# A change to a kernel

A Trainium2 kernel in raw Bass. Each change is traced through the code before it is run; then its result is given, and at the end why.

## The inputs

From the reference program:

~~~python
kernel_name = 'mk_audio_tower_d1_tok_audfeat512_r4_4256e5'
~~~

The reference program's inputs, by name, type and shape:

~~~text
x: float32 [128, 250, 21]
L0_tok_W: float32 [128, 336]
L0_tok_b: float32 [128]
L0_attn_B: float32 [128, 64]
L0_attn_Ct: float32 [128, 64]
L0_attn_D: float32 [128]
L0_attn_log_step: float32 [128]
L0_attn_p: complex64 [64]
L0_attn_q: complex64 [64]
L0_attn_lam: complex64 [64]
L0_ffn_Wq: float32 [128, 512]
L0_ffn_Wgate: float32 [128, 4]
L0_ffn_Wk: float32 [128, 512]
L0_ffn_Wv: float32 [128, 512]
L0_ffn_Wb: float32 [128, 8]
L0_ffn_Wa: float32 [128, 8]
L0_ffn_A_log: float32 [8]
L0_ffn_dt_bias: float32 [8]
L0_ffn_Wg: float32 [128, 512]
L0_ffn_o_norm_weight: float32 [64]
L0_ffn_Wo: float32 [512, 128]
~~~

## The kernel

This version passes the check below. Parts that the changes do not touch are left out, as marked.

~~~python
from contextlib import ExitStack
import numpy as np
import concourse.bass as bass
from concourse import mybir
ALU = mybir.AluOpType
ACT = mybir.ActivationFunctionType
AX = mybir.AxisListType
F32 = mybir.dt.float32
B = 128
T = 31
TP = 32
D = 128
NF = 21
STEPS = 250
KP = 4 * NF
NQ = 64
E = 4
H = 8
DK = 64
NC = H // 2
NS = 64
G = 4
NG = 8
DD = 4
ND = D // DD
SERIES = 8
def toks(i):
    return range(G * i, min(G * i + G, T))
# ... lines 29 to 64 left out
def pack(parts):
    at, n = {}, 0
    for k, v in parts.items():
        at[k] = (n, v.shape[1])
        n += v.shape[1]
    return at, np.ascontiguousarray(np.concatenate(list(parts.values()), axis=1))
def build(nc, xT, early, early_at, late, late_at, out):
    ctx = ExitStack()
    with ctx:
        def sb(name, shape):
            return ctx.enter_context(nc.sbuf_tensor(name, shape, F32))
        def sem(name):
            return ctx.enter_context(nc.semaphore(name))
        SY, SC = T * T, T * TP
        HEAD = E * (SY + SC)
# ... lines 80 to 82 left out
        vbuf = sb("vbuf", [128, 4096])
# ... lines 84 to 88 left out
        sq = sb("sq", [128, 4, 512])
# ... lines 90 to 99 left out
        nrm = sb("nrm", [128, 2, T])
        qnb = sb("qnb", [128, 2, TP])
        qn = sb("qn", [128, 2, TP])
        def late_(name, rows=128):
            a, n = late_at[name]
            return keep[0:rows, a:a + n]
        wproj = [late_("w%d" % i) for i in range(4)]
        wo = late_("wo").rearrange("p (c d) -> p c d", c=NC)
        AC = [(arena[:, n * HEAD:n * HEAD + E * SY].rearrange("p (e t s) -> p e t s", e=E, t=T),
               arena[:, n * HEAD + E * SY:(n + 1) * HEAD].rearrange("p (e t s) -> p e t s", e=E, t=T)) for n in range(2)]
        diag = [arena[:, n * HEAD:n * HEAD + E * SY].rearrange("p (e x) -> p e x", e=E)[:, :, 0:SY:T + 1] for n in range(2)]
        KQ = kqs[:, 0:2 * 32 * 2 * T].rearrange("p (r n x) -> p r n x", r=2, n=32)
        S1 = s1[:].rearrange("p (h b x) -> p h b x", h=2, b=TP)
        V = vbuf[:].rearrange("p (b c) -> p b c", b=TP)
        RS = vbuf[:].rearrange("p (j n) -> p j n", j=4)
        GT = gbuf[:].rearrange("p (j b t) -> p j b t", j=4, b=TP)
        GX = gbuf[:].rearrange("p (j n) -> p j n", j=4)
        KQB = kqct[:, 0:2 * T * TP].rearrange("p (x s) -> p x s", x=2 * T)
        kdiag = kqct[:, 0:T * (TP + 1):TP + 1]
        CT = kqct[:, 2 * T * TP:].rearrange("p (h b t) -> p h b t", h=2, b=TP)
        xs = arena[0:KP, 0:NQ * B].rearrange("p (q b) -> p q b", q=NQ)
# ... lines 121 to 123 left out
        def tenant(n):
            used[0] += n
            assert used[0] <= 2 * HEAD
            return arena[:, used[0] - n:used[0]]
        first = tenant(early.shape[1])
        def early_(name, rows=128):
            a, n = early_at[name]
            return first[0:rows, a:a + n]
# ... lines 132 to 141 left out
        Z = kqs[:, 0:T * D].rearrange("p (l d) -> p l d", l=T)
        RB = s1[:, 0:T * D].rearrange("p (l d) -> p l d", l=T)
        RC = vbuf[:, 0:T * D].rearrange("p (l d) -> p l d", l=T)
        RBC = gbuf[:, 0:T * D].rearrange("p (l d) -> p l d", l=T)
        toep = kqct[:, 0:ND * DD * T].rearrange("p (g c t) -> p g c t", g=ND, c=DD)
        ut = kqs[:].rearrange("p (g b) -> p g b", g=ND)
        rts = vbuf[:, 0:20 * TP].rearrange("p (c b) -> p c b", c=20)
        rt = vbuf[:, 640:640 + 20 * TP].rearrange("p (c t) -> p c t", c=20)
        scr = [vbuf[:, 1280 + 256 * n:1536 + 256 * n].rearrange("p (h t) -> p h t", h=H) for n in range(8)]
        cmp = vbuf[:, 3328:3840].rearrange("p (e f t) -> p e f t", e=E, f=E)
        psum = ctx.enter_context(nc.psum_tensor("psum", [128, 8, 512], F32))
        PA, PB, CP = (0, 1), (2, 3), 4
        early_in, late_in, out_done = sem("early_in"), sem("late_in"), sem("out_done")
        x_in = [sem("x_in%d" % n) for n in range(4)]
        step_done, z_done, zsq_done, den_done, ri_done = (sem(n) for n in ("step_done", "z_done", "zsq_done", "den_done", "ri_done"))
        rb_done, rc_done, rbc_done, wk_done = (sem(n) for n in ("rb_done", "rc_done", "rbc_done", "wk_done"))
        roots_done, at_done, atT_done, att_done = (sem(n) for n in ("roots_done", "at_done", "atT_done", "att_done"))
        taps_done, kt_done, shift_done, toep_done = (sem(n) for n in ("taps_done", "kt_done", "shift_done", "toep_done"))
        tok_done, tok_taken, var_done, sd_done, u_done = (sem(n) for n in ("tok_done", "tok_taken", "var_done", "sd_done", "u_done"))
        uT_done, uT_taken, conv_done, conv_taken = (sem(n) for n in ("uT_done", "uT_taken", "conv_done", "conv_taken"))
        hn_done, hnT_done, hnT_taken, pads_zero = (sem(n) for n in ("hn_done", "hnT_done", "hnT_taken", "pads_zero"))
        route_done, route_taken, pre_done, exp_done, routed = (sem(n) for n in ("route_done", "route_taken", "pre_done", "exp_done", "routed"))
        qk_done, qk_taken, sq_q, norm_done, norm_taken = (sem(n) for n in ("qk_done", "qk_taken", "sq_q", "norm_done", "norm_taken"))
        score_done, score_taken, kqb_done, nin_done, nrm_done = (sem(n) for n in ("score_done", "score_taken", "kqb_done", "nin_done", "nrm_done"))
        first_decay, prep_done, solved, summed, ct_done = (sem(n) for n in ("first_decay", "prep_done", "solved", "summed", "ct_done"))
        v_done, v_taken, g_done, g_taken = (sem(n) for n in ("v_done", "v_taken", "g_done", "g_taken"))
        core_done, core_sq, core_gated, ms_done, ms_taken = (sem(n) for n in ("core_done", "core_sq", "core_gated", "ms_done", "ms_taken"))
        rs_done, x_done, wo_ready, wo_done, h_done = (sem(n) for n in ("rs_done", "x_done", "wo_ready", "wo_done", "h_done"))
# ... lines 170 to 172 left out
        def groups():
            for a in range(0, T, 8):
                yield a, min(a + 8, T)
        def scale(tt, link):
            both = KQB[:, :, 0:T]
            rows = nrm[:].rearrange("p a t -> p (a t)").rearrange("p (x o) -> p x o", o=1).broadcast_to([128, 2 * T, T])
            cols = nrm[:, 0:1, :].broadcast_to([128, 2 * T, T])
            link(tt(both, both, rows, ALU.mult))
            link(tt(both, both, cols, ALU.mult))
        def products(tt, link, n):
            A, C = AC[n % 2]
            for a, z in groups():
                q = KQB[:, T + a:T + z, 0:z].rearrange("p (o t) s -> p o t s", o=1).broadcast_to([128, E, z - a, z])
                k = KQB[:, a:z, 0:z].rearrange("p (o t) s -> p o t s", o=1).broadcast_to([128, E, z - a, z])
                link(tt(C[:, :, a:z, 0:z], A[:, :, a:z, 0:z], q, ALU.mult))
                last = tt(A[:, :, a:z, 0:z], A[:, :, a:z, 0:z], k, ALU.mult)
                if z < T:
                    link(last)
            return last
        def total(tt, link, n):
            C = AC[n % 2][1]
# ... lines 194 to 203 left out
        def _(sp):
            rows = xT[0:62 * KP, :].rearrange("(q p) b -> p q b", p=KP)
            last = (STEPS - 1) * NF
            sp.dma_start(first, early).then_inc(early_in, 16)
            for n in range(3):
                sp.dma_start(xs[:, 16 * n:16 * n + 16, :], rows[:, 16 * n:16 * n + 16, :]).then_inc(x_in[n], 16)
            sp.dma_start(xs[:, 48:62, :], rows[:, 48:62, :]).then_inc(x_in[3], 16)
            sp.dma_start(xs[0:2 * NF, 62, :], xT[62 * KP:62 * KP + 2 * NF, :]).then_inc(x_in[3], 16)
            for q, p in ((62, 2), (62, 3), (63, 0), (63, 1), (63, 2), (63, 3)):
                sp.dma_start(xs[p * NF:(p + 1) * NF, q, :], xT[last:last + NF, :]).then_inc(x_in[3], 16)
            sp.dma_start(keep[:], late).then_inc(late_in, 16)
            for i in range(NG):
                sp.wait_ge(h_done, NG * (NC - 1) + i + 1)
                a, z = toks(i)[0], toks(i)[-1] + 1
                sp.dma_start(out[:, a:z, :], h[:, a:z, :]).then_inc(out_done, 16)
            sp.wait_ge(out_done, 16 * NG)
        @block.tensor
        def _(pe):
            mm = nc.tensor.matmul
            def den(i):
                if i == 0:
                    pe.wait_ge(early_in, 16)
                pe.wait_ge(zsq_done, i + 1)
                if i >= 2:
                    pe.wait_ge(ri_done, i - 1)
                a, n = toks(i)[0], len(toks(i))
                mm(psum[:, PB[i % 2], 0:n * D], early_("pair"), RB[:, a:a + n, :].rearrange("p l d -> p (l d)"),
                   start=True, stop=True).then_inc(den_done, 1)
            def tok(i):
                if i % 2 == 0:
                    pe.wait_ge(x_in[i // 2], 16 if i < 6 else 16 * 8)
                elif i < 7:
                    pe.wait_ge(x_in[i // 2 + 1], 16 if i < 5 else 16 * 8)
                if i >= 2:
                    pe.wait_ge(tok_taken, i - 1)
# ... lines 239 to 260 left out
            pe.wait_ge(at_done, 1)
            nc.tensor.transpose(psum[0:2 * T, CP + 1, 0:D], atc, early_("eye")).then_inc(atT_done, 1)
            pe.wait_ge(att_done, 1)
            mm(psum[0:T, CP + 1, D:2 * D], early_("dft", 2 * T), att[0:2 * T, :], start=True, stop=True).then_inc(taps_done, 1)
            def uT(i):
                if i == 0:
# ... lines 267 to 310 left out
            for b in range(TP):
                last = mm(psum[:, PB[b // 16], (b % 16) * 20:(b % 16) * 20 + 20], hnT[:, b].rearrange("p j t -> p (j t)"),
                          late_("wr"), start=True, stop=True, skip_group_check=True)
            last.then_inc(route_done, 1)
            def scores(c):
                if c == 0:
                    pe.wait_ge(route_taken, 2)
                elif c == 1:
                    pe.wait_ge(g_taken, 8)
                elif c == 2:
                    pe.wait_ge(qk_taken, 32)
                else:
                    pe.wait_ge(g_taken, 16)
                    pe.wait_ge(ms_taken, 8 * (c - 2))
                for g in range(5):
                    if g < 4:
                        for i in range(2):
                            for w in range(2):
                                n = 16 * c + 4 * g + 2 * i + w
                                if g or i:
                                    pe.wait_ge(qk_taken, n - 1)
                                b = 8 * g + 4 * i
                                mm(psum[:, PA[w], :], wproj[1 - w][:, c * 128:(c + 1) * 128],
                                   hnT[:, b:b + 4].rearrange("p b j t -> p (b j t)"), start=True, stop=True).then_inc(qk_done, 1)
                    if g:
                        n = 4 * c + g - 1
                        pe.wait_ge(sq_q, n + 1)
                        if g == 1 and c:
                            pe.wait_ge(norm_taken, c)
                            if c >= 2:
                                pe.wait_ge(core_gated, 2 * (c - 2))
                                pe.wait_ge(core_sq, 8 * (c - 2))
                        for i in range(8):
                            b = 8 * (g - 1) + i
                            k = 2 * ((g - 1) % 2) + i // 4
                            last = mm(psum[:, CP, 2 * b:2 * b + 2], sq[:, k, (i % 4) * 128:(i % 4 + 1) * 128],
                                      late_("head2"), start=True, stop=True, skip_group_check=True)
                        last.then_inc(norm_done, 1)
                        pe.wait_ge(qk_taken, 4 * (n + 1))
                        if g > 1:
                            pe.wait_ge(score_taken, n)
                        for i in range(8):
                            for j in range(4):
                                for hh in range(2):
                                    x = KQ[64 * hh:64 * hh + 64, (g - 1) % 2, 4 * i + j, :]
                                    last = mm(psum[32 * j:32 * j + 32, PB[hh], i * 2 * T:(i + 1) * 2 * T], x[:, 0:TP], x,
                                              start=True, stop=True, tile_position=(64 * hh, 32 * j), skip_group_check=True)
                        last.then_inc(score_done, 1)
            def values_gate(c):
                if c:
                    pe.wait_ge(h_done, NG * c)
                else:
                    pe.wait_ge(qk_taken, 16)
                for i in range(8):
                    if i:
                        pe.wait_ge(v_taken, 8 * c + i)
                    for m in range(4):
                        last = mm(psum[:, PA[0], m * 128:(m + 1) * 128], hnT[:, 4 * i + m].rearrange("p j t -> p (j t)"),
                                  wproj[2][:, c * 128:(c + 1) * 128], start=True, stop=True, skip_group_check=True)
                    last.then_inc(v_done, 1)
                    if i:
                        pe.wait_ge(g_taken, 8 * c + i)
                    mm(psum[:, PA[1], :], wproj[3][:, c * 128:(c + 1) * 128],
                       hnT[:, 4 * i:4 * i + 4].rearrange("p b j t -> p (b j t)"), start=True, stop=True).then_inc(g_done, 1)
            def core(c):
                pe.wait_ge(ct_done, 2 * c + 2)
                pe.wait_ge(v_taken, 8 * c + 8)
                pe.wait_ge(norm_taken, min(c + 3, NC))
                for r in range(2):
                    if r or c:
                        pe.wait_ge(core_gated, 2 * c + r)
                        pe.wait_ge(core_sq, 4 * (2 * c + r))
                    for i in range(16):
                        b = 16 * r + i
                        for hh in range(2):
                            for j in range(4):
                                last = mm(psum[64 * hh:64 * hh + 64, CP + j, i * TP:(i + 1) * TP],
                                          V[32 * j:32 * j + 32, b, 64 * hh:64 * hh + 64], CT[32 * j:32 * j + 32, hh, b, :],
                                          start=True, stop=True, tile_position=(32 * j, 64 * hh), skip_group_check=True)
                    last.then_inc(core_done, 1)
                pe.wait_ge(score_taken, 4 * min(c + 3, NC))
                for i in range(8):
                    pe.wait_ge(core_sq, 8 * c + i + 1)
                    if i >= 2:
                        pe.wait_ge(ms_taken, 8 * c + i - 1)
                    mm(psum[:, PB[i % 2], :], late_("headsum"), sq[:, i % 4, :], start=True, stop=True).then_inc(ms_done, 1)
                pe.wait_ge(x_done, 2 * c + 2)
                pe.wait_ge(wo_ready, 1)
                pe.wait_ge(qk_taken, 16 * min(c + 3, NC))
                pe.wait_ge(g_taken, 8 * c + 8)
                for i in range(NG):
                    if i >= 2:
                        pe.wait_ge(h_done, NG * c + i - 1)
                    for m, t in enumerate(toks(i)):
                        last = mm(psum[:, PA[i % 2], m * D:(m + 1) * D], GT[:, :, :, t].rearrange("p j b -> p (j b)"),
                                  wo[:, c, :], start=True, stop=True, skip_group_check=True)
                    last.then_inc(wo_done, 1)
            scores(0)
            values_gate(0)
            scores(1)
            scores(2)
            core(0)
            values_gate(1)
            scores(3)
            core(1)
            values_gate(2)
            core(2)
            values_gate(3)
            core(3)
        @block.scalar
        def _(act):
            steps = [0]
            def link(ins):
                steps[0] += 1
                ins.then_inc(act_step, 1)
                act.wait_ge(act_step, steps[0])
            f = nc.scalar.activation
            def log_and_exp():
                nc.scalar.preload_act_table_set("natural_log_exp_and_others")
            log_and_exp()
            act.wait_ge(early_in, 16)
            f(step, early_("lstep_row"), ACT.Exp).then_inc(step_done, 1)
            f(ws[:, 7:8], early_("lstep_col"), ACT.Exp).then_inc(step_done, 1)
            for i in range(NG):
                a, n = toks(i)[0], len(toks(i))
                act.wait_ge(z_done, i + 1)
                f(RB[:, a:a + n, :], Z[:, a:a + n, :], ACT.Square).then_inc(zsq_done, 1)
            def ln_root(k, i):
                a, z = toks(i)[0], toks(i)[-1] + 1
                act.wait_ge(var_done, NG * k + i + 1)
                link(f(lnv[:, a:z], ln2[:, a:z, 1], ACT.Ln, bias=early_("eps")))
                f(lnr[:, a:z], lnv[:, a:z], ACT.Exp, scale=-0.5).then_inc(sd_done, 1)
            def ln_apply(k, i, done):
                act.wait_ge(lnm_done, NG * k + i + 1)
                for t in toks(i)[2:]:
                    o = u[:, t, :] if k else u1[:, :, t, :]
                    x = h[:, t, :] if k else h[:, t, :].rearrange("p (g c) -> p g c", c=DD)
                    last = f(o, x, ACT.Identity, scale=lnr[:, t:t + 1], bias=lnm[:, t:t + 1])
                last.then_inc(done, 1)
            def inverse(i):
                a, n = toks(i)[0], len(toks(i))
                act.wait_ge(den_done, i + 1)
                r = RC[:, a:a + n, :]
                link(f(r, psum[:, PB[i % 2], 0:n * D].rearrange("p (l d) -> p l d", l=n), ACT.Ln))
                f(r, r, ACT.Exp, scale=-1.0).then_inc(rinv_done, 1)
            inverse(0)
            inverse(1)
# ... lines 458 to 464 left out
            for i in range(NG):
# ... lines 466 to 468 left out
                f(ut[0:DD * T, 4 * i:4 * i + 4, :], psum[0:DD * T, PB[i % 2], :].rearrange("p (g b) -> p g b", g=4),
                  ACT.Copy).then_inc(uT_taken, 1)
            for i in range(NG):
                ln_root(1, i)
# ... lines 473 to 475 left out
            for i in range(NG):
                a, n = toks(i)[0], len(toks(i))
                act.wait_ge(hnT_done, i + 1)
                f(hnT[:, :, :, a:a + n].rearrange("p b j t -> p t j b"),
                  psum[:, PA[i % 2], 0:n * D].rearrange("p (t j b) -> p t j b", t=n, j=4), ACT.Copy).then_inc(hnT_taken, 1)
            act.wait_ge(route_done, 1)
            for k in range(2):
                f(rts[:, :, 16 * k:16 * k + 16].rearrange("p c b -> p b c"),
                  psum[:, PB[k], 0:320].rearrange("p (b c) -> p b c", b=16), ACT.Copy).then_inc(route_taken, 1)
            act.wait_ge(pre_done, 1)
            f(scr[0][:, 0:4, :], scr[0][:, 0:4, :], ACT.Exp).then_inc(exp_done, 1)
            f(scr[1], rt[:, 4:12, :], ACT.Exp, scale=-1.0).then_inc(exp_done, 1)
            f(scr[2], scr[2], ACT.Exp).then_inc(exp_done, 1)
            f(late_("alog"), late_("alog"), ACT.Exp).then_inc(exp_done, 1)
            act.wait_ge(pre_done, 2)
            f(decay[:], decay[:], ACT.Exp).then_inc(exp_done, 1)
            def scores(c):
                for g in range(5):
                    if g < 4:
                        n = 4 * c + g
                        if n >= 2:
                            act.wait_ge(score_done, n - 1)
                            act.wait_ge(norm_done, n - 1)
                        for i in range(2):
                            for w in range(2):
                                act.wait_ge(qk_done, 4 * n + 2 * i + w + 1)
                                f(KQ[:, g % 2, 16 * i:16 * i + 16, w * T:(w + 1) * T],
                                  psum[:, PA[w], :].rearrange("p (n t) -> p n t", t=TP)[:, :, 0:T], ACT.Silu).then_inc(qk_taken, 1)
                            act.wait_ge(qk_taken, 4 * n + 2 * i + 2)
                            if n == 0:
                                act.wait_ge(pads_zero, 1)
                            if g == 0 and c >= 3 and i == 0:
                                act.wait_ge(ms_done, 8 * (c - 2))
                            last = f(sq[:, 2 * (g % 2) + i, :].rearrange("p (n t) -> p n t", t=TP)[:, :, 0:T],
                                     KQ[:, g % 2, 16 * i:16 * i + 16, T:2 * T], ACT.Square)
                        last.then_inc(sq_q, 1)
                    if g:
                        n = 4 * c + g - 1
                        if g == 1 and c:
                            act.wait_ge(kqb_done, 2 * c)
                        act.wait_ge(score_done, n + 1)
                        f(S1[:, :, 8 * (g - 1):8 * g, :].rearrange("p h b x -> p h (b x)"),
                          psum[:, PB[0]:PB[0] + 2, 0:16 * T], ACT.Copy).then_inc(score_taken, 1)
                if c:
                    act.wait_ge(kqb_done, 2 * c)
                f(qnb[:], psum[:, CP, 0:64].rearrange("p (b h) -> p h b", h=2), ACT.Copy).then_inc(norm_taken, 1)
            def norms(n):
                act.wait_ge(nin_done, n + 1)
                if n:
                    act.wait_ge(prep_done, n)
                log_and_exp()
                link(f(nin[:], nin[:], ACT.Ln))
                f(nrm[:], nin[:], ACT.Exp, scale=-0.5).then_inc(nrm_done, 1)
            def values_gate(c):
                if c == 0:
                    act.wait_ge(routed, 1)
                if c:
                    act.wait_ge(x_done, 2 * c)
                    act.wait_ge(wo_done, NG * c)
                for i in range(8):
                    act.wait_ge(v_done, 8 * c + i + 1)
                    f(V[:, 4 * i:4 * i + 4, :].rearrange("p b c -> p (b c)"), psum[:, PA[0], :], ACT.Silu).then_inc(v_taken, 1)
                    act.wait_ge(g_done, 8 * c + i + 1)
                    f(GT[:, :, 4 * i:4 * i + 4, :].rearrange("p j b t -> p b j t"),
                      psum[:, PA[1], :].rearrange("p (b j t) -> p b j t", b=4, j=4), ACT.Silu).then_inc(g_taken, 1)
            def core(c):
                def square(i):
                    act.wait_ge(core_done, 2 * c + i // 4 + 1)
                    if i >= 4:
                        act.wait_ge(ms_done, 8 * c + i - 3)
                    f(sq[:, i % 4, :], psum[:, CP + i % 4, :], ACT.Square).then_inc(core_sq, 1)
                def log_ms(i):
                    act.wait_ge(ms_done, 8 * c + i + 1)
                    act.wait_ge(core_done, 2 * c + 2)
                    f(RS[:, i % 4, 512 * (i // 4):512 * (i // 4) + 512], psum[:, PB[i % 2], :], ACT.Ln,
                      scale=1.0 / DK, bias=late_("eps")).then_inc(ms_taken, 1)
                def inverse_rms(r):
                    act.wait_ge(ms_taken, 8 * c + 4 * r + 4)
                    t = RS[:, :, 512 * r:512 * r + 512]
                    f(t, t, ACT.Exp, scale=-0.5).then_inc(rs_done, 1)
                act.wait_ge(norm_done, 4 * min(c + 3, NC))
                log_and_exp()
                for i in range(4):
                    square(i)
                for i in range(4):
                    log_ms(i)
                    square(4 + i)
                inverse_rms(0)
                for i in range(4, 8):
                    log_ms(i)
                inverse_rms(1)
            scores(0)
            norms(0)
            values_gate(0)
            norms(1)
            scores(1)
            norms(2)
            norms(3)
            scores(2)
            norms(4)
            core(0)
            values_gate(1)
            norms(5)
            scores(3)
            norms(6)
            core(1)
            values_gate(2)
            norms(7)
            core(2)
            values_gate(3)
            core(3)
        @block.gpsimd
        def _(pool):
            steps = [0]
            def link(ins):
                steps[0] += 1
                ins.then_inc(pool_step, 1)
                pool.wait_ge(pool_step, steps[0])
            tt = nc.gpsimd.tensor_tensor
            for i in range(NG):
                a, n = toks(i)[0], len(toks(i))
                bt, ct = (early_(k).rearrange("p (o d) -> p o d", o=1).broadcast_to([128, n, D]) for k in ("bt", "ct"))
                pool.wait_ge(ri_done, i + 1)
                tt(RC[:, a:a + n, :], Z[:, a:a + n, :], ct, ALU.mult).then_inc(rc_done, 1)
                pool.wait_ge(rc_done, i + 1)
                tt(RBC[:, a:a + n, :], RC[:, a:a + n, :], bt, ALU.mult).then_inc(rbc_done, 1)
            nc.gpsimd.memset(hnT[:, :, :, T:TP], 0.0).then_inc(pads_zero, 1)
            pool.wait_ge(hnT_taken, NG)
            link(nc.gpsimd.memset(arena[:], 0.0))
            def prepare(n):
                A = AC[n % 2][0]
                if n == 0:
                    pool.wait_ge(routed, 1)
                if n >= 2:
                    pool.wait_ge(solved, n - 1)
                link(nc.gpsimd.tensor_copy(diag[n % 2], betas[:, n, :, 0:T]))
                for t in range(1, T):
                    last = tt(A[:, :, t, 0:t], A[:, :, t - 1, 0:t],
                              decay[:, n, :, t:t + 1].broadcast_to([128, E, t]), ALU.mult)
                    if n or t < T - 1:
                        link(last)
                if n == 0:
                    last.then_inc(first_decay, 1)
                    return
                pool.wait_ge(nrm_done, n + 1)
                pool.wait_ge(kqb_done, n + 1)
                scale(tt, link)
                if n >= 2:
                    pool.wait_ge(ct_done, n - 1)
                products(tt, link, n).then_inc(prep_done, 1)
            prepare(0)
            prepare(1)
            for n in range(H - 1):
                pool.wait_ge(solved, n + 1)
                total(tt, link, n).then_inc(summed, 1)
                if n + 2 < H:
                    prepare(n + 2)
        @block.vector
        def _(dve):
            steps = [0]
            def link(ins):
                steps[0] += 1
                ins.then_inc(dve_step, 1)
                dve.wait_ge(dve_step, steps[0])
            tt, ts, stt = nc.vector.tensor_tensor, nc.vector.tensor_scalar, nc.vector.scalar_tensor_tensor
            def over_l(x, n):
                return x.rearrange("p (o d) -> p o d", o=1).broadcast_to([128, n, D])
# ... lines 643 to 671 left out
            def resolvent(i):
                a, n = toks(i)[0], len(toks(i))
                r, w, zz = RC[:, a:a + n, :], RBC[:, a:a + n, :], Z[:, a:a + n, :]
                dve.wait_ge(rinv_done, i + 1)
                link(tt(w, psum[:, PB[i % 2], 0:n * D].rearrange("p (l d) -> p l d", l=n), r, ALU.mult))
                link(stt(r, w, -2.0, r, ALU.add, ALU.mult))
                tt(zz, zz, r, ALU.mult).then_inc(ri_done, 1)
                dve.wait_ge(ri_done, i + 1)
                tt(RB[:, a:a + n, :], zz, over_l(early_("bt"), n), ALU.mult).then_inc(rb_done, 1)
            def ln_stats(k, i):
                for t in toks(i):
                    last = nc.vector.bn_stats(ln6[:, t, :], h[:, t, :])
                link(last)
                for t in toks(i):
                    last = nc.vector.bn_aggr(ln2[:, t, :], ln6[:, t, :])
                last.then_inc(var_done, 1)
# ... lines 688 to 696 left out
            def embed(i):
                a, n = toks(i)[0], len(toks(i))
                dve.wait_ge(tok_done, i + 1)
                tt(h[:, a:a + n, :], psum[:, PA[i % 2], 0:n * D].rearrange("p (t d) -> p t d", t=n), over_l(brow, n),
                   ALU.add).then_inc(tok_taken, 1)
                dve.wait_ge(tok_taken, i + 1)
# ... lines 703 to 714 left out
            K = [kk[:, :, k] for k in range(8)]
# ... lines 716 to 740 left out
            dve.wait_ge(atT_done, 1)
            nc.vector.tensor_copy(att[0:2 * T, :], psum[0:2 * T, CP + 1, 0:D]).then_inc(att_done, 1)
            dve.wait_ge(taps_done, 1)
            link(nc.vector.tensor_copy(kt[0:T, :], psum[0:T, CP + 1, D:2 * D]))
# ... lines 745 to 752 left out
            for i in range(NG):
                dve.wait_ge(conv_done, i + 1)
                hv = h[:, :, 16 * i:16 * i + 16].rearrange("p t c -> p c t")
                tt(hv, hv, psum[:, CP + i % 2, 0:16 * T].rearrange("p (c t) -> p c t", c=16), ALU.add).then_inc(conv_taken, 1)
            dve.wait_ge(conv_taken, NG)
            for i in range(NG):
# ... lines 759 to 762 left out
            dve.wait_ge(late_in, 16)
            ts(wo[:], wo[:], late_("ow"), None, ALU.mult).then_inc(wo_ready, 1)
            dve.wait_ge(route_taken, 2)
            link(nc.vector.transpose(rt.rearrange("p c t -> p (c t)"), rts.rearrange("p c b -> p (c b)")))
# ... lines 767 to 771 left out
            link(tt(scr[4], rt[:, 12:20, :], dt, ALU.add))
            stt(scr[2], scr[4], -1.0, scr[4], ALU.mult, ALU.min).then_inc(pre_done, 1)
            for e in range(E):
                me = lg[:, e:e + 1, :]
# ... lines 776 to 808 left out
            dve.wait_ge(exp_done, 5)
            nc.vector.memset(CT[:, :, :, T:TP], 0.0).then_inc(routed, 1)
            def take_scores(n):
                c, hh = n // 2, n % 2
                dve.wait_ge(score_taken, 4 * c + 4)
                if n:
                    dve.wait_ge(prep_done, n)
                link(nc.vector.transpose(KQB, S1[:, hh].rearrange("p b x -> p x b")))
                if hh == 0:
                    dve.wait_ge(norm_taken, c + 1)
                    link(nc.vector.transpose(qn[:].rearrange("p h t -> p (h t)"), qnb[:].rearrange("p h b -> p (h b)")))
                if n:
                    dve.wait_ge(nrm_done, n)
                ts(nin[:, 0, :], kdiag, 1e-6, None, ALU.add).then_inc(kqb_done, 1)
                ts(nin[:, 1, :], qn[:, hh, 0:T], 1e-6, 64.0, ALU.add, ALU.mult).then_inc(nin_done, 1)
            def solve(n, r0, r1):
                A, C = AC[n % 2]
                if n and r0 == T - 1:
                    dve.wait_ge(solved, n)
                for r in range(r0, r1, -1):
                    m = T - r
                    p = prod[:, 0:E * m * r].rearrange("p (e t s) -> p e t s", e=E, t=m)
                    link(tt(p, C[:, :, r:T, r:r + 1].broadcast_to([128, E, m, r]),
                            A[:, :, r:r + 1, 0:r].broadcast_to([128, E, m, r]), ALU.mult))
                    last = tt(C[:, :, r:T, 0:r], C[:, :, r:T, 0:r], p, ALU.subtract)
                    if r > 1:
                        link(last)
                    else:
                        last.then_inc(solved, 1)
            def turn(n):
                dve.wait_ge(summed, n + 1)
                if n >= 2 and n % 2 == 0:
                    dve.wait_ge(core_done, n)
                nc.vector.transpose(CT[:, n % 2, :, 0:T].rearrange("p b t -> p t b"), AC[n % 2][1][:, 0]).then_inc(ct_done, 1)
            def gate(c, r):
                dve.wait_ge(core_sq, 8 * c + 4 * r + 4)
                dve.wait_ge(g_taken, 8 * c + 8)
                x = GX[:, :, 512 * r:512 * r + 512]
                tt(x, psum[:, CP:CP + 4, :], x, ALU.mult).then_inc(core_gated, 1)
            def normalise(c):
                for r in range(2):
                    dve.wait_ge(rs_done, 2 * c + r + 1)
                    dve.wait_ge(core_gated, 2 * c + r + 1)
                    x = GX[:, :, 512 * r:512 * r + 512]
                    tt(x, x, RS[:, :, 512 * r:512 * r + 512], ALU.mult).then_inc(x_done, 1)
            def residual(c):
                for i in range(NG):
                    a, n = toks(i)[0], len(toks(i))
                    dve.wait_ge(wo_done, NG * c + i + 1)
                    tt(h[:, a:a + n, :], h[:, a:a + n, :], psum[:, PA[i % 2], 0:n * D].rearrange("p (t d) -> p t d", t=n),
                       ALU.add).then_inc(h_done, 1)
            beside = {(n, 0): [(turn, n - 1)] for n in range(1, H)}
            for c in (0, 1):
                beside[2 * c + 3, 0] = [(gate, c, 0)]
                beside[2 * c + 3, 1] = [(gate, c, 1), (turn, 2 * c + 2)]
                beside[2 * c + 3, 2] = [(normalise, c)]
                beside[2 * c + 3, 3] = [(residual, c)]
            beside[6, 1] = [(gate, 2, 0)]
            beside[6, 2] = [(gate, 2, 1)]
            beside[7, 0].append((normalise, 2))
            beside[7, 1] = [(residual, 2)]
            quarters = (T - 1, 23, 17, 11, 0)
            take_scores(0)
            dve.wait_ge(nrm_done, 1)
            dve.wait_ge(kqb_done, 1)
            scale(tt, link)
            dve.wait_ge(first_decay, 1)
            products(tt, link, 0).then_inc(prep_done, 1)
            for n in range(H):
                if n + 1 < H:
                    take_scores(n + 1)
                dve.wait_ge(prep_done, n + 1)
                for k in range(4):
                    solve(n, quarters[k], quarters[k + 1])
                    for what, *args in beside.get((n, k), ()):
                        what(*args)
            dve.wait_ge(solved, H)
            total(tt, link, H - 1).then_inc(summed, 1)
            turn(H - 1)
            gate(NC - 1, 0)
            gate(NC - 1, 1)
            normalise(NC - 1)
            residual(NC - 1)
def kernel(**inputs):
    import concourse.bacc as bacc
    from concourse.bass_utils import run_bass_kernel_spmd
    a = {k: np.asarray(v) for k, v in inputs.items()}
    def row(v):
        return np.broadcast_to(v.reshape(1, -1), (128, v.size))
    def twice(v):
        return np.concatenate([v, v], axis=0)
    def parts(v):
        return np.ascontiguousarray(v).view(np.float32).reshape(NS, 2)
    tables = shape_constants()
    xT = np.ascontiguousarray(a["x"].transpose(1, 2, 0).reshape(STEPS * NF, B))
    tokW = np.zeros((128, 4 * D), np.float32)
    tokW[:KP] = a["L0_tok_W"].reshape(D, NF, 16).transpose(2, 1, 0).reshape(4, KP, D).transpose(1, 0, 2).reshape(KP, 4 * D)
    lam, p, q = (parts(a["L0_attn_" + k]) for k in ("lam", "p", "q"))
    pq = np.concatenate([np.concatenate([lam[:, 0:1], lam[:, 1:2]], axis=0), twice(p), twice(q)], axis=1)
    early_at, early = pack({
        "tokW": tokW, "tokb": row(a["L0_tok_b"]), "bt": twice(a["L0_attn_B"].T), "ct": twice(a["L0_attn_Ct"].T),
        "lstep_row": row(a["L0_attn_log_step"]), "lstep_col": a["L0_attn_log_step"].reshape(128, 1),
        "dskip": row(a["L0_attn_D"]), "pq": pq, "eps": np.full((128, 1), 1e-5, np.float32),
        **{k: tables[k] for k in ("eye", "pair", "tan2", "tan1", "sel", "dft", "shift", "same")}})
    late_at, late = pack({
        "w0": a["L0_ffn_Wq"], "w1": a["L0_ffn_Wk"], "w2": a["L0_ffn_Wv"], "w3": a["L0_ffn_Wg"],
        "wr": np.concatenate([a["L0_ffn_Wgate"], a["L0_ffn_Wb"], a["L0_ffn_Wa"]], axis=1),
        "wo": a["L0_ffn_Wo"].reshape(NC, 128, D).transpose(1, 0, 2).reshape(128, NC * D),
        "alog": row(a["L0_ffn_A_log"]), "dtb": row(a["L0_ffn_dt_bias"]), "ow": twice(a["L0_ffn_o_norm_weight"].reshape(64, 1)),
        "eps": np.full((128, 1), 1e-5, np.float32), "headsum": tables["headsum"], "head2": tables["head2"]})
    nc = bacc.Bacc("TRN2", target_bir_lowering=False, num_devices=1)
    arrays = {"in_xT_dram": xT, "in_early_dram": early, "in_late_dram": late}
    args = [nc.dram_tensor(k, v.shape, F32, kind="ExternalInput").ap() for k, v in arrays.items()]
    out = nc.dram_tensor("out_0_dram", (B, T, D), F32, kind="ExternalOutput").ap()
    build(nc, args[0], args[1], early_at, args[2], late_at, out)
    r = run_bass_kernel_spmd(nc, [arrays], core_ids=[0])
    return r.results[0]["out_0_dram"]
~~~

## The check

Each version is built for the chip and then run in the instruction-level simulator with its race detector on. The run must end, and the outputs must be finite and agree with the reference within bounds. A version can fail by a data race, a semaphore race, a deadlock, NaN or inf, wrong values, a read of memory that it has not written, or a refusal by the build. The simulator fills memory that was never written with NaN and refuses most reads of bytes that still belong to an earlier tile. The race detector takes semaphore waits and drains, with what follows from them, as order. Queue order serves between TensorE's matmuls and transposes, except in the row-tile case below; on another engine it does not order a compute instruction's write after an earlier compute instruction's read, whatever the distance. It also counts as data races, when nothing orders them, two engines on one PSUM bank and 32-partition quadrant, reads included; two matmuls from different row tiles of one tiling mode into one bank and quadrant; and two Pool instructions in which different Q7 cores both read or both write the same 16 partitions, the cores being counted from each operand's start partition. A wait on an engine's compute instruction covers its earlier compute instructions. Most reads of SBUF or PSUM bytes last written under another tensor's name are refused, padding included.

## Change 1, to the kernel above

~~~diff
--- before.py
+++ after.py
@@ -111,7 +111,7 @@
         KQ = kqs[:, 0:2 * 32 * 2 * T].rearrange("p (r n x) -> p r n x", r=2, n=32)
         S1 = s1[:].rearrange("p (h b x) -> p h b x", h=2, b=TP)
         V = vbuf[:].rearrange("p (b c) -> p b c", b=TP)
-        RS = vbuf[:].rearrange("p (j n) -> p j n", j=4)
+        RS = vbuf[:].rearrange("p (r j n) -> p r j n", r=2, j=4)
         GT = gbuf[:].rearrange("p (j b t) -> p j b t", j=4, b=TP)
         GX = gbuf[:].rearrange("p (j n) -> p j n", j=4)
         KQB = kqct[:, 0:2 * T * TP].rearrange("p (x s) -> p x s", x=2 * T)
@@ -151,6 +151,12 @@
         cmp = vbuf[:, 3328:3840].rearrange("p (e f t) -> p e f t", e=E, f=E)
         psum = ctx.enter_context(nc.psum_tensor("psum", [128, 8, 512], F32))
         PA, PB, CP = (0, 1), (2, 3), 4
+        def core_banks(c, r):
+            return 0 if c == NC - 1 and r else CP
+        def sums_bank(c, i):
+            return CP + i % 2 if c == NC - 1 else PB[i % 2]
+        def wo_bank(c, i):
+            return CP + 2 + i % 2 if c == NC - 1 else PA[i % 2]
         early_in, late_in, out_done = sem("early_in"), sem("late_in"), sem("out_done")
         x_in = [sem("x_in%d" % n) for n in range(4)]
         step_done, z_done, zsq_done, den_done, ri_done = (sem(n) for n in ("step_done", "z_done", "zsq_done", "den_done", "ri_done"))
@@ -321,7 +327,8 @@
                     pe.wait_ge(qk_taken, 32)
                 else:
                     pe.wait_ge(g_taken, 16)
-                    pe.wait_ge(ms_taken, 8 * (c - 2))
+                if c >= 2:
+                    pe.wait_ge(ms_taken, 8 * (c - 2) + 4)
                 for g in range(5):
                     if g < 4:
                         for i in range(2):
@@ -335,20 +342,15 @@
                     if g:
                         n = 4 * c + g - 1
                         pe.wait_ge(sq_q, n + 1)
-                        if g == 1 and c:
-                            pe.wait_ge(norm_taken, c)
-                            if c >= 2:
-                                pe.wait_ge(core_gated, 2 * (c - 2))
-                                pe.wait_ge(core_sq, 8 * (c - 2))
+                        if n:
+                            pe.wait_ge(norm_taken, n)
+                            pe.wait_ge(score_taken, n)
                         for i in range(8):
-                            b = 8 * (g - 1) + i
                             k = 2 * ((g - 1) % 2) + i // 4
-                            last = mm(psum[:, CP, 2 * b:2 * b + 2], sq[:, k, (i % 4) * 128:(i % 4 + 1) * 128],
+                            last = mm(psum[:, PB[0], 16 * T + 2 * i:16 * T + 2 * i + 2], sq[:, k, (i % 4) * 128:(i % 4 + 1) * 128],
                                       late_("head2"), start=True, stop=True, skip_group_check=True)
                         last.then_inc(norm_done, 1)
                         pe.wait_ge(qk_taken, 4 * (n + 1))
-                        if g > 1:
-                            pe.wait_ge(score_taken, n)
                         for i in range(8):
                             for j in range(4):
                                 for hh in range(2):
@@ -372,28 +374,47 @@
                         pe.wait_ge(g_taken, 8 * c + i)
                     mm(psum[:, PA[1], :], wproj[3][:, c * 128:(c + 1) * 128],
                        hnT[:, 4 * i:4 * i + 4].rearrange("p b j t -> p (b j t)"), start=True, stop=True).then_inc(g_done, 1)
-            def core(c):
-                pe.wait_ge(ct_done, 2 * c + 2)
+            def core(c, r, heads=(0, 1)):
+                last_chunk = c == NC - 1
+                if last_chunk:
+                    if r:
+                        pe.wait_ge(g_taken, 8 * NC)
+                        pe.wait_ge(v_taken, 8 * NC)
+                        pe.wait_ge(ms_taken, 8 * c)
+                    else:
+                        pe.wait_ge(core_gated, 2 * c)
+                        pe.wait_ge(core_sq, 8 * c)
+                elif r or c:
+                    pe.wait_ge(core_gated, 2 * c + r)
+                    pe.wait_ge(core_sq, 4 * (2 * c + r))
                 pe.wait_ge(v_taken, 8 * c + 8)
-                pe.wait_ge(norm_taken, min(c + 3, NC))
-                for r in range(2):
-                    if r or c:
-                        pe.wait_ge(core_gated, 2 * c + r)
-                        pe.wait_ge(core_sq, 4 * (2 * c + r))
-                    for i in range(16):
-                        b = 16 * r + i
-                        for hh in range(2):
+                for hh in heads:
+                    pe.wait_ge(ct_done, 2 * c + hh + 1)
+                for i in range(16):
+                    b = 16 * r + i
+                    for hh in heads:
+                        for o in (64 * hh, 64 * hh + 32):
                             for j in range(4):
-                                last = mm(psum[64 * hh:64 * hh + 64, CP + j, i * TP:(i + 1) * TP],
-                                          V[32 * j:32 * j + 32, b, 64 * hh:64 * hh + 64], CT[32 * j:32 * j + 32, hh, b, :],
-                                          start=True, stop=True, tile_position=(32 * j, 64 * hh), skip_group_check=True)
+                                last = mm(psum[o:o + 32, core_banks(c, r) + j, i * TP:(i + 1) * TP],
+                                          V[32 * j:32 * j + 32, b, o:o + 32], CT[32 * j:32 * j + 32, hh, b, :],
+                                          start=True, stop=True, tile_position=(32 * j, o), skip_group_check=True)
+                if heads[-1] == 1:
                     last.then_inc(core_done, 1)
-                pe.wait_ge(score_taken, 4 * min(c + 3, NC))
-                for i in range(8):
+            def sums(c, r):
+                if c == NC - 1:
+                    pe.wait_ge(core_gated, 2 * c + 1)
+                elif r == 0:
+                    pe.wait_ge(score_taken, 4 * min(c + 2, NC))
+                    pe.wait_ge(norm_taken, 4 * min(c + 2, NC))
+                else:
+                    pe.wait_ge(score_taken, 4 * min(c + 3, NC))
+                    pe.wait_ge(norm_taken, 4 * min(c + 3, NC))
+                for i in range(4 * r, 4 * r + 4):
                     pe.wait_ge(core_sq, 8 * c + i + 1)
                     if i >= 2:
                         pe.wait_ge(ms_taken, 8 * c + i - 1)
-                    mm(psum[:, PB[i % 2], :], late_("headsum"), sq[:, i % 4, :], start=True, stop=True).then_inc(ms_done, 1)
+                    mm(psum[:, sums_bank(c, i), :], late_("headsum"), sq[:, i % 4, :], start=True, stop=True).then_inc(ms_done, 1)
+            def project(c):
                 pe.wait_ge(x_done, 2 * c + 2)
                 pe.wait_ge(wo_ready, 1)
                 pe.wait_ge(qk_taken, 16 * min(c + 3, NC))
@@ -402,21 +423,27 @@
                     if i >= 2:
                         pe.wait_ge(h_done, NG * c + i - 1)
                     for m, t in enumerate(toks(i)):
-                        last = mm(psum[:, PA[i % 2], m * D:(m + 1) * D], GT[:, :, :, t].rearrange("p j b -> p (j b)"),
+                        last = mm(psum[:, wo_bank(c, i), m * D:(m + 1) * D], GT[:, :, :, t].rearrange("p j b -> p (j b)"),
                                   wo[:, c, :], start=True, stop=True, skip_group_check=True)
                     last.then_inc(wo_done, 1)
             scores(0)
             values_gate(0)
             scores(1)
-            scores(2)
-            core(0)
-            values_gate(1)
-            scores(3)
-            core(1)
-            values_gate(2)
-            core(2)
-            values_gate(3)
-            core(3)
+            for c in range(NC - 1):
+                core(c, 0)
+                sums(c, 0)
+                if c + 2 < NC:
+                    scores(c + 2)
+                core(c, 1)
+                sums(c, 1)
+                project(c)
+                values_gate(c + 1)
+            for hh in range(2):
+                for r in range(2):
+                    core(NC - 1, r, (hh,))
+            sums(NC - 1, 0)
+            sums(NC - 1, 1)
+            project(NC - 1)
         @block.scalar
         def _(act):
             steps = [0]
@@ -504,8 +531,8 @@
                             act.wait_ge(qk_taken, 4 * n + 2 * i + 2)
                             if n == 0:
                                 act.wait_ge(pads_zero, 1)
-                            if g == 0 and c >= 3 and i == 0:
-                                act.wait_ge(ms_done, 8 * (c - 2))
+                            if g == 0 and c >= 2 and i == 0:
+                                act.wait_ge(ms_done, 8 * (c - 2) + 4)
                             last = f(sq[:, 2 * (g % 2) + i, :].rearrange("p (n t) -> p n t", t=TP)[:, :, 0:T],
                                      KQ[:, g % 2, 16 * i:16 * i + 16, T:2 * T], ACT.Square)
                         last.then_inc(sq_q, 1)
@@ -514,11 +541,11 @@
                         if g == 1 and c:
                             act.wait_ge(kqb_done, 2 * c)
                         act.wait_ge(score_done, n + 1)
+                        act.wait_ge(norm_done, n + 1)
+                        f(qnb[:, :, 8 * (g - 1):8 * g], psum[:, PB[0], 16 * T:16 * T + 16].rearrange("p (b h) -> p h b", h=2),
+                          ACT.Copy).then_inc(norm_taken, 1)
                         f(S1[:, :, 8 * (g - 1):8 * g, :].rearrange("p h b x -> p h (b x)"),
                           psum[:, PB[0]:PB[0] + 2, 0:16 * T], ACT.Copy).then_inc(score_taken, 1)
-                if c:
-                    act.wait_ge(kqb_done, 2 * c)
-                f(qnb[:], psum[:, CP, 0:64].rearrange("p (b h) -> p h b", h=2), ACT.Copy).then_inc(norm_taken, 1)
             def norms(n):
                 act.wait_ge(nin_done, n + 1)
                 if n:
@@ -538,52 +565,37 @@
                     act.wait_ge(g_done, 8 * c + i + 1)
                     f(GT[:, :, 4 * i:4 * i + 4, :].rearrange("p j b t -> p b j t"),
                       psum[:, PA[1], :].rearrange("p (b j t) -> p b j t", b=4, j=4), ACT.Silu).then_inc(g_taken, 1)
-            def core(c):
-                def square(i):
-                    act.wait_ge(core_done, 2 * c + i // 4 + 1)
-                    if i >= 4:
+            def core(c, r):
+                tiles = range(4 * r, 4 * r + 4)
+                if c < NC - 1:
+                    act.wait_ge(norm_done, 4 * min(c + 2 + r, NC))
+                log_and_exp()
+                act.wait_ge(core_done, 2 * c + r + 1)
+                for i in tiles:
+                    if i >= 4 or c:
                         act.wait_ge(ms_done, 8 * c + i - 3)
-                    f(sq[:, i % 4, :], psum[:, CP + i % 4, :], ACT.Square).then_inc(core_sq, 1)
-                def log_ms(i):
+                    f(sq[:, i % 4, :], psum[:, core_banks(c, r) + i % 4, :], ACT.Square).then_inc(core_sq, 1)
+                for i in tiles:
                     act.wait_ge(ms_done, 8 * c + i + 1)
-                    act.wait_ge(core_done, 2 * c + 2)
-                    f(RS[:, i % 4, 512 * (i // 4):512 * (i // 4) + 512], psum[:, PB[i % 2], :], ACT.Ln,
-                      scale=1.0 / DK, bias=late_("eps")).then_inc(ms_taken, 1)
-                def inverse_rms(r):
-                    act.wait_ge(ms_taken, 8 * c + 4 * r + 4)
-                    t = RS[:, :, 512 * r:512 * r + 512]
-                    f(t, t, ACT.Exp, scale=-0.5).then_inc(rs_done, 1)
-                act.wait_ge(norm_done, 4 * min(c + 3, NC))
-                log_and_exp()
-                for i in range(4):
-                    square(i)
-                for i in range(4):
-                    log_ms(i)
-                    square(4 + i)
-                inverse_rms(0)
-                for i in range(4, 8):
-                    log_ms(i)
-                inverse_rms(1)
+                    f(RS[:, r, i % 4, :], psum[:, sums_bank(c, i), :], ACT.Ln, scale=1.0 / DK, bias=late_("eps")).then_inc(ms_taken, 1)
+                act.wait_ge(ms_taken, 8 * c + 4 * r + 4)
+                f(RS[:, r], RS[:, r], ACT.Exp, scale=-0.5).then_inc(rs_done, 1)
             scores(0)
             norms(0)
             values_gate(0)
             norms(1)
             scores(1)
             norms(2)
-            norms(3)
-            scores(2)
-            norms(4)
-            core(0)
-            values_gate(1)
-            norms(5)
-            scores(3)
-            norms(6)
-            core(1)
-            values_gate(2)
-            norms(7)
-            core(2)
-            values_gate(3)
-            core(3)
+            for c in range(NC - 1):
+                norms(2 * c + 3)
+                core(c, 0)
+                if c + 2 < NC:
+                    scores(c + 2)
+                    norms(2 * c + 4)
+                core(c, 1)
+                values_gate(c + 1)
+            core(NC - 1, 0)
+            core(NC - 1, 1)
         @block.gpsimd
         def _(pool):
             steps = [0]
@@ -815,7 +827,7 @@
                     dve.wait_ge(prep_done, n)
                 link(nc.vector.transpose(KQB, S1[:, hh].rearrange("p b x -> p x b")))
                 if hh == 0:
-                    dve.wait_ge(norm_taken, c + 1)
+                    dve.wait_ge(norm_taken, 4 * c + 4)
                     link(nc.vector.transpose(qn[:].rearrange("p h t -> p (h t)"), qnb[:].rearrange("p h b -> p (h b)")))
                 if n:
                     dve.wait_ge(nrm_done, n)
@@ -844,28 +856,35 @@
                 dve.wait_ge(core_sq, 8 * c + 4 * r + 4)
                 dve.wait_ge(g_taken, 8 * c + 8)
                 x = GX[:, :, 512 * r:512 * r + 512]
-                tt(x, psum[:, CP:CP + 4, :], x, ALU.mult).then_inc(core_gated, 1)
-            def normalise(c):
-                for r in range(2):
-                    dve.wait_ge(rs_done, 2 * c + r + 1)
-                    dve.wait_ge(core_gated, 2 * c + r + 1)
-                    x = GX[:, :, 512 * r:512 * r + 512]
-                    tt(x, x, RS[:, :, 512 * r:512 * r + 512], ALU.mult).then_inc(x_done, 1)
+                tt(x, psum[:, core_banks(c, r):core_banks(c, r) + 4, :], x, ALU.mult).then_inc(core_gated, 1)
+            def normalise(c, r):
+                dve.wait_ge(rs_done, 2 * c + r + 1)
+                dve.wait_ge(core_gated, 2 * c + r + 1)
+                x = GX[:, :, 512 * r:512 * r + 512]
+                tt(x, x, RS[:, r], ALU.mult).then_inc(x_done, 1)
             def residual(c):
                 for i in range(NG):
                     a, n = toks(i)[0], len(toks(i))
                     dve.wait_ge(wo_done, NG * c + i + 1)
-                    tt(h[:, a:a + n, :], h[:, a:a + n, :], psum[:, PA[i % 2], 0:n * D].rearrange("p (t d) -> p t d", t=n),
+                    tt(h[:, a:a + n, :], h[:, a:a + n, :], psum[:, wo_bank(c, i), 0:n * D].rearrange("p (t d) -> p t d", t=n),
                        ALU.add).then_inc(h_done, 1)
-            beside = {(n, 0): [(turn, n - 1)] for n in range(1, H)}
-            for c in (0, 1):
-                beside[2 * c + 3, 0] = [(gate, c, 0)]
-                beside[2 * c + 3, 1] = [(gate, c, 1), (turn, 2 * c + 2)]
-                beside[2 * c + 3, 2] = [(normalise, c)]
-                beside[2 * c + 3, 3] = [(residual, c)]
+            beside = {}
+            for n in range(1, H):
+                if n % 2 == 0:
+                    beside[n, 0] = [(take_scores, n + 1), (turn, n - 1)]
+                elif n + 1 < H:
+                    beside[n, 1] = [(take_scores, n + 1)]
+            for c in range(NC - 2):
+                beside[2 * c + 2, 2] = [(gate, c, 0)]
+                beside[2 * c + 2, 3] = [(normalise, c, 0)]
+                beside[2 * c + 3, 2] = [(gate, c, 1), (turn, 2 * c + 2)]
+                beside[2 * c + 3, 3] = [(normalise, c, 1)]
+                beside[2 * c + 4, 0] += [(residual, c)]
+            beside[1, 0] = [(turn, 0)]
             beside[6, 1] = [(gate, 2, 0)]
-            beside[6, 2] = [(gate, 2, 1)]
-            beside[7, 0].append((normalise, 2))
+            beside[6, 2] = [(normalise, 2, 0)]
+            beside[6, 3] = [(gate, 2, 1)]
+            beside[7, 0] = [(turn, 6), (normalise, 2, 1)]
             beside[7, 1] = [(residual, 2)]
             quarters = (T - 1, 23, 17, 11, 0)
             take_scores(0)
@@ -874,9 +893,8 @@
             scale(tt, link)
             dve.wait_ge(first_decay, 1)
             products(tt, link, 0).then_inc(prep_done, 1)
+            take_scores(1)
             for n in range(H):
-                if n + 1 < H:
-                    take_scores(n + 1)
                 dve.wait_ge(prep_done, n + 1)
                 for k in range(4):
                     solve(n, quarters[k], quarters[k + 1])
@@ -887,7 +905,8 @@
             turn(H - 1)
             gate(NC - 1, 0)
             gate(NC - 1, 1)
-            normalise(NC - 1)
+            normalise(NC - 1, 0)
+            normalise(NC - 1, 1)
             residual(NC - 1)
 def kernel(**inputs):
     import concourse.bacc as bacc
~~~

### Trace

1. Hunks in order.
 - `RS` is re-viewed `(r j n)` on `vbuf`.
 - New `core_banks`, `sums_bank`, `wo_bank` choose PSUM banks.
 - PE `scores`: new `ms_taken` wait, norms moved from bank `CP` to `PB[0]` columns 496..511, `norm_taken`/`score_taken` waits for each n.
 - PE `core` splits into `core(c, r, heads)`, `sums`, `project`; each head uses two 32-column tiles; a new order interleaves `scores(c + 2)`.
 - ACT `scores`: `ms_done` wait from c=2, `qnb` copied per group. ACT `core(c, r)` is split, with a new order.
 - DVE: `norm_taken` 4c+4, gate/normalise/residual on the new banks and `RS`, a new `beside`, `take_scores(1)` hoisted.

2. `RS` on `vbuf`. `RS[:, r]` is columns 2048r..2048r+2047; `V` has 128 columns per b, so b 0..15 is columns 0..2047. ACT `core(c, 0)` writes `RS[:, 0]` after `core_done` 2c+1, when the PE reads of b 0..15 are over; `core(c, 1)` reads only b 16..31. For c=3 the increments sit on the hh=1 calls: 7 after (r=0, hh=1), 8 after (r=1, hh=1), and a wait covers earlier matmuls. The Exp in place follows `ms_taken` 8c+4r+4. The next `V` write waits `x_done` 2c+2, after normalise read both halves. All bytes carry one tensor name.

3. Norms in `PB[0]`. 16·T = 496 and 496+16 = 512, so it fits the bank. Can the norm matmul meet a reader? n=0 follows `route_taken` 2; n=5 waits `norm_taken` 5 and `score_taken` 5, so both ACT copies of the preceding group are over. The score matmuls then enter columns 0..495 of the same bank without a semaphore. Norm is a full-array matmul and scores with hh=0 use rows 0..63: different tiling modes, and `PB[0]` holds only that one row tile of the 64-row mode. The collision rule concerns row tiles of one mode, and bytes are disjoint. Every group is one start matmul, so by the Trainium skill clearing the bits leaves finished data alone. ACT waits `score_done` n+1 and `norm_done` n+1 before reading.

4. `qnb`. Four copies of 8 b cover all 32 columns. The c≥1 rewrite follows `kqb_done` 2c, waited at g==1 just above; the transpose reading `qnb` is linked before that increment. DVE reads after `norm_taken` 4c+4.

5. `PB` shared by sums and scores. `sums(0, 0)` waits `score_taken` 8 and `norm_taken` 8. `scores(2)` waits `ms_taken` 4; `scores(3)` waits 12. `sums(0, 1)` waits 12 and 12; `sums(1, 1)` and `sums(2, *)` wait 16. Within sums, tile i from 2 on waits `ms_taken` 8c+i-1. For c=1, i=0 the preceding `project(0)` waited `x_done` 2, which follows all eight Ln reads.

6. `sq`. `core(0, 0)` waits `norm_done` 8 and `core(0, 1)` waits 12, so score squares were consumed. `scores(2)` waits `ms_done` 4 before overwriting the four slots. `core(1, 0)`, i=0 waits `ms_done` 5, the last sums read of slot 0; i=4 waits 9. For c=3, i=0 waits 21. All slots are closed.

7. `core` tiles and banks. Row tile j always writes bank CP+j (or j for the final r=1), so row tiles never share a bank. `V[32 * j:..., b, o:o + 32]` gives M=32 at output partition o and tile `(32 * j, o)`: legal, and the same products. `core(0, 1)` waits `core_gated` 1 and `core_sq` 4; `core(1, 0)` waits 2 and 8. ACT square and DVE gate on the same banks are separated by gate's `core_sq` 8c+4r+4.

8. Last chunk. Does r=1 in banks 0..3 hit late readers? It waits `g_taken` 32, `v_taken` 32, `ms_taken` 24, and `project(2)` in PA was drained through `h_done` 24 in `values_gate(3)`. `sums(3, *)` writes banks 4, 5 after `core_gated` 7, and that gate itself waited `core_sq` 28, so ACT squares are over too. `project` writes 6, 7 under the same chain, and `residual` reads `wo_bank`. Gate r=1 reads 0..3, where nothing else writes any more. Of `ct_done`, hh=0 needs only 7, and it reads only `CT` half 0, while turn 7 writes half 1; its earlier reader ended at `core_done` 6, waited in turn 6.

9. PA banks. `scores(2)` starts after `qk_taken` 32; `scores(3)` after `g_taken` 16, which ACT issues after the V copies. `project(0)` waits `qk_taken` 48 and `g_taken` 8. `values_gate(c)` waits `h_done` 8c.

10. `beside` coverage. take_scores: 0, 1 up front, 2 at (1,1), 3 at (2,0), 4 at (3,1), 5 at (4,0), 6 at (5,1), 7 at (6,0). Turns: (1,0), (2,0), (3,2), (4,0), (5,2), (6,0), (7,0), end. Gates, normalises and residuals 0..2 each appear once, in counter order; chunk 3 is at the end. `beside[2 * c + 4, 0] +=` meets existing lists at 4 and 6.

11. Deadlock, trips n=1..4. take_scores(2) needs `score_taken` 8: ACT ran norms(1) and scores(1), needing only `nin_done` 2, `prep_done` 1, `kqb_done` 2. At (2,0) take_scores(3) needs `prep_done` 3, already met before solve(2); norms(3) follows. Turn 1 then gives `ct_done` 2, so `core(0, 0)` runs, ACT squares, PE sums, gate at (2,2), normalise at (2,3). `scores(2)` needs `kqb_done` 4, met. take_scores(4) at (3,1) feeds norms(4); `core(0, 1)` has `core_gated` 1; gate at (3,2), turn 2 with `core_done` 2, normalise at (3,3). `values_gate(1)` on ACT needs `wo_done` 8, hence residual 0 at (4,0), preceded by take_scores(5), whose `prep_done` 5 depends on norms(4) and turn 2, both earlier. No cycle.

12. Later trips. n=5,6 repeat this by two: norms(5) comes after `values_gate(1)`, and prepare(5) finishes before solve(5). norms(7) follows `values_gate(2)`, which needs residual 1 at (6,0); solve(7) waits it. Chunk 2: gate at (6,1), then `core(2, 1)`, gate at (6,3), normalise and residual in trip 7. ACT `core(2, *)` needs only `norm_done` 16. It closes.

13. DVE reuse. `KQB` is overwritten after `prep_done` n. Does the `qn` rewrite meet the earlier nin read? `prep_done` n implies `nrm_done` n and so `nin_done` n. `nin` waits `nrm_done` n. `CT[:, 0]` waits `core_done` n, which now counts two per chunk as before; half 1 rewrites follow that wait.

14. Every semaphore still has one incrementing engine, and the table preload precedes Ln/Exp in each split `core`. `total` is partly left out but unchanged. Nothing found fails. The riskiest new access is the norm output beside the scores in `PB[0]`, closed by `pe.wait_ge(norm_taken, n)`, `pe.wait_ge(score_taken, n)` and ACT's two done waits. The forecast is a pass.

Verdict before the run: it passes the check (chance of passing: 86 in 100).

### Result

The version passed the check.

## Why change 1 passed

A near version failed with a data race:

~~~text
PsumBankConflict: PSUM bank conflict (core 0): PE WRITE(psum) and the earlier Activation READ(psum) both use PSUM bank 2, partitions 0-31, and nothing orders them: the earlier instruction is Activation instruction #141 and engine PE is only synchronized with Activation instructions through #140.
Prior Instruction I-4794 : ACT Activation out=[dt.float32@s1_set+992:[[3968, 128], [1984, 2], [1, 496]]] in=[dt.float32@psum_set+1024:[[4096, 128], [512, 2], [1, 496]], 0, 1, 0] func=ActivationFunctionType.Copy  update:S[score_taken]++1
[cut]
~~~

From that version to this one:

~~~diff
--- before.py
+++ after.py
@@ -345,4 +345,5 @@
                         if n:
                             pe.wait_ge(norm_taken, n)
+                            pe.wait_ge(score_taken, n)
                         for i in range(8):
                             k = 2 * ((g - 1) % 2) + i // 4
@@ -351,6 +352,4 @@
                         last.then_inc(norm_done, 1)
                         pe.wait_ge(qk_taken, 4 * (n + 1))
-                        if n:
-                            pe.wait_ge(score_taken, n)
                         for i in range(8):
                             for j in range(4):
~~~

The easiest place to break was moving the head norms into `PB[0]`, PSUM bank 2. ACT's `S1` copy reads that bank through `psum[:, PB[0]:PB[0] + 2, 0:16 * T]`. The columns are disjoint (norms 496..511, scores 0..495), but the check and the Trainium skill's PSUM page both forbid two engines on one bank and quadrant, whatever the columns.

ACT copies `qnb` first and increments `norm_taken`, then copies `S1` and increments `score_taken`. So `norm_taken` alone leaves the second copy unordered. `pe.wait_ge(score_taken, n)`, placed before the norm matmuls, covers both.

The near version waited for `score_taken` only after those matmuls. Its message names the ACT Copy that updates `score_taken`, instruction #141, with PE synchronized through #140, likely the `qnb` copy just before it. Input `psum_set+1024` is bank 2 (2 × 512 elements). Output `s1_set+992` is 2 × 496, the third group of a chunk, so the PE write is likely the fourth group's norm matmul; the message does not give the chunk.

Before change 1 the norms went to bank `CP`, 4, which the `S1` copy does not read, so the later `score_taken` wait was early enough. The deciding rule is in the check, the skill page and the message.

The trace in hindsight. The forecast was right. Step 3 decided it: it names both waits ahead of the norm matmuls.

Step 14 is false in "Every semaphore still has one incrementing engine": `prep_done` and `summed` are each incremented by DVE and Pool. They are ordered: Pool's first `prep_done` follows `kqb_done` 2, which DVE gives after waiting for `prep_done` 1; DVE's last `summed` follows `turn(6)`, which waits for `summed` 7.

Step 12 is false in "needs only `norm_done` 16": ACT `core(2, r)` also waits for `core_done` 5 or 6 and for `ms_done`. Its "normalise and residual in trip 7" leaves out `normalise(2, 0)`, which `beside` puts at (6,2). Step 11 is false in "needing only `nin_done` 2, `prep_done` 1, `kqb_done` 2": `scores(1)` also waits for `qk_done`, `score_done` and `norm_done`. No conclusion turns on these.

The pass settles the deadlock and bank doubts in the simulator; the chip is not run.

To carry over. When a matmul output moves into a PSUM bank that another engine already reads, check that the writer waits for the last read of that bank, not merely for the read of its own columns.
